# A change to a kernel

A Trainium2 kernel in Tile for eight cores. Each change is traced through the code before it is run; then its result is given, and at the end why.

## The inputs

From the reference program:

~~~python
kernel_name = 'mk_conv_preact_d2_conv_nchw256_746050'
~~~

The reference program's inputs, by name, type and shape, before any split over the cores:

~~~text
x: bfloat16 [8, 256, 128, 128]
L0_conv_Wp: bfloat16 [512, 256]
L0_conv_bp: bfloat16 [512]
L0_conv_Wm: bfloat16 [256, 256]
L0_conv_bm: bfloat16 [256]
L0_conv_alpha: bfloat16 [1]
L0_conv_beta: bfloat16 [1]
L1_conv_w1: bfloat16 [16, 256]
L1_conv_w2: bfloat16 [256, 16]
~~~

## The kernel

This version passes the check below.

~~~python
import numpy as np
from concourse import mybir
import concourse.bass as bass
from concourse.libnrt import get_dma_mask_from_physical, PhysicalAddress, logical_to_physical_core_id
BF = mybir.dt.bfloat16
F32 = mybir.dt.float32
ACTF = mybir.ActivationFunctionType
ALU = mybir.AluOpType
AX = mybir.AxisListType
NARM = 128
def input_shard_spec():
    return {"x": (None, None, ("core_a", "core_b"), "hbm")}
def _phys(arm, rank):
    tgt = arm.logical - arm.logical % 8 + rank
    return logical_to_physical_core_id(tgt, 0 if NARM == 128 else arm.logical // 128, trn_type="TRN2")
def _route(arm, rank):
    dst = logical_to_physical_core_id(arm.logical - arm.logical % 8 + rank, 0, trn_type="TRN2")
    pa = PhysicalAddress.from_phys(dst, node_id=arm.node_id_4)
    return pa, get_dma_mask_from_physical(arm.pa.phys, dst)
def _send(cc, arm, targets, src, sem):
    dsts = []
    for rank, ap in targets:
        pa, mask = _route(arm, rank)
        dsts.append(bass.Dst(ap, rid=pa.rid, pnc=pa.pnc, write_sem=sem.sem if hasattr(sem, "sem") else sem))
    cc.remote_dma_fused([bass.RemoteDMATransfer(dma_engine_mask=mask, src=src, dsts=dsts)])
def kernel(tc, ins, outs):
    from contextlib import ExitStack
    nc = tc.nc
    x, Wp, bp, Wm, bm = (ins[k] for k in ("x", "L0_conv_Wp", "L0_conv_bp", "L0_conv_Wm", "L0_conv_bm"))
    alpha, beta, w1, w2 = (ins[k] for k in ("L0_conv_alpha", "L0_conv_beta", "L1_conv_w1", "L1_conv_w2"))
    out = outs[0]
    NI = 8
    V, A, P, G = nc.vector, nc.scalar, nc.tensor, nc.gpsimd
    groups = [list(range(8))]
    pid = nc.sync.partition_id()
    is0 = nc.sync.snap(pid == 0)
    with ExitStack() as es:
        def pool(name, bufs):
            return es.enter_context(tc.sbuf_pool(name=name, bufs=bufs))
        def ppool(name, bufs):
            return es.enter_context(tc.psum_pool(name=name, bufs=bufs))
        const = pool("const", 1)
        xp = pool("xp", 5)
        ro_p = pool("ro", 2)
        yp_p = pool("yp", 2)
        sq_p = pool("sq", 2)
        bt_p = pool("bt", 7)
        oh_p = pool("oh", 5)
        land_p = pool("land", 3)
        w = pool("w", 2)
        u = pool("u", 1)
        sm = pool("sm", 2)
        ps_sim = ppool("ps_sim", 2)
        ps_bt = ppool("ps_bt", 2)
        ps_mm = ppool("ps_mm", 2)
        ps_ag = ppool("ps_ag", 1)
        ps_s = ppool("ps_s", 1)
        nc.scalar.preload_act_table_set("natural_log_exp_and_others")
        eyeb_np = np.eye(128, dtype=np.float32)
        grp_np = np.kron(np.eye(16), np.ones((8, 8))).astype(np.float32)
        b32_np = np.kron(np.eye(4), np.ones((32, 32))).astype(np.float32)
        cmask_np = np.zeros((128, 2, 2), np.float32)
        for pch in range(128):
            cmask_np[pch, (pch // 32) // 2, (pch // 32) % 2] = 1
        par_np = np.zeros((128, 4), np.float32)
        par_np[0::2, 0] = 1
        par_np[1::2, 1] = 1
        par_np[:, 2:4] = -par_np[:, 0:2]
        ex_np = np.zeros((128, 128), np.float32)
        ex_np[0:16] = grp_np[0:128:8]
        cst = np.concatenate([eyeb_np, grp_np, b32_np, cmask_np.reshape(128, 4), par_np, ex_np], axis=1)
        cst_sb = const.tile([128, 520], F32, name="cst_sb")
        nc.sync.dma_start(out=cst_sb[:], in_=nc.inline_tensor(cst, name="cst_all")[:, :])
        idf = cst_sb[:, 0:128]
        grp = cst_sb[:, 128:256]
        cmask = cst_sb[:, 384:388].rearrange("p (a b) -> p a b", a=2)
        exp16 = cst_sb[0:16, 392:520]
        par = cst_sb[:, 388:392]
        idb = const.tile([128, 128], BF, name="idb")
        V.tensor_copy(out=idb[:], in_=idf)
        b32 = const.tile([128, 128], BF, name="b32")
        V.tensor_copy(out=b32[:], in_=cst_sb[:, 256:384])
        dm = const.tile([128, 2], F32, name="dm")
        dg_np = np.zeros((8, 2), np.float32)
        for r in range(8):
            if r % 2 == r // 4:
                dg_np[r, (r // 2) % 2] = 1
        dgt = nc.inline_tensor(dg_np, name="dgt")
        nc.sync.dma_start(out=dm[:], in_=dgt[bass.ds(pid, 1), :].to_broadcast([128, 2]))
        pv_ = nc.vector.partition_id()
        hb = nc.vector.snap(pv_ % 2)
        hg = nc.gpsimd.snap(nc.gpsimd.partition_id() % 2)
        stg = land_p.tile([128, 7, 1024], BF, name="land")
        wst = stg[:, 0, 0:1024].rearrange("p (g c) -> p g c", g=4)
        nc.scalar.dma_start(out=wst, in_=Wp.rearrange("(g p) c -> p g c", p=128))
        wmst = stg[:, 1, 0:512].rearrange("p (g c) -> p g c", g=2)
        nc.scalar.dma_start(out=wmst, in_=Wm.rearrange("(g p) c -> p g c", p=128))
        w1st = stg[0:16, 2, 0:256]
        nc.scalar.dma_start(out=w1st, in_=w1[:, :])
        w2st = stg[:, 3, 0:32].rearrange("p (g c) -> p g c", g=2)
        nc.scalar.dma_start(out=w2st, in_=w2.rearrange("(g p) c -> p g c", p=128))
        bst = const.tile([128, 2], BF, name="bst")
        nc.scalar.dma_start(out=bst[:], in_=bm.rearrange("(g p) -> p g", p=128))
        bpp_st = const.tile([128, 2], BF, name="bpp_st")
        for fc in range(8):
            nc.scalar.dma_start(out=bpp_st[32 * (fc % 4):32 * (fc % 4) + 32, fc // 4:fc // 4 + 1],
                                in_=bp[64 * fc:64 * fc + 32].rearrange("(p o) -> p o", o=1))
        bpv_st = stg[:, 4, 0:512]
        nc.scalar.dma_start(out=bpv_st, in_=bp.rearrange("(o d) -> o d", o=1).to_broadcast([128, 512]))
        ab_st = const.tile([128, 2], BF, name="ab_st")
        nc.scalar.dma_start(out=ab_st[:, 0:1], in_=alpha.rearrange("(o f) -> o f", o=1).to_broadcast([128, 1]))
        nc.scalar.dma_start(out=ab_st[:, 1:2], in_=beta.rearrange("(o f) -> o f", o=1).to_broadcast([128, 1]))
        bmc = const.tile([128, 2], F32, name="bmc")
        V.tensor_copy(out=bmc[:], in_=bst[:])
        bpp = const.tile([128, 2], F32, name="bpp")
        V.tensor_copy(out=bpp[:], in_=bpp_st[:])
        bpv = const.tile([128, 4, 32], F32, name="bpv")
        bpv5 = bpv_st.rearrange("p (g f t j) -> p g f t j", g=4, f=2, t=2)
        V.tensor_scalar(out=bpv[:], in0=bpv5[:, :, 0, 1, :], scalar1=par[:, 0:1], scalar2=None, op0=ALU.mult)
        V.scalar_tensor_tensor(out=bpv[:], in0=bpv5[:, :, 1, 1, :], scalar=par[:, 1:2], in1=bpv[:], op0=ALU.mult, op1=ALU.add)
        abf = const.tile([128, 2], F32, name="abf")
        V.tensor_copy(out=abf[:], in_=ab_st[:])
        WpT = const.tile([128, 2, 2, 8, 32], BF, name="WpT")
        for g in range(4):
            pt = ps_bt.tile([128, 4, 128], BF, name="bt_ps")
            for a in range(2):
                P.transpose(pt[:, a, :], wst[:, g, 128 * a:128 * a + 128], idb[:])
            for a in range(2):
                for t in range(2):
                    V.tensor_copy(out=WpT[:, a, t, 2 * g:2 * g + 2, :],
                                  in_=pt[:, a, :].rearrange("p (f t j) -> p t f j", f=2, t=2)[:, t])
        WmT = const.tile([128, 2, 256], BF, name="WmT")
        for a in range(2):
            pt = ps_bt.tile([128, 4, 128], BF, name="bt_ps")
            for g in range(2):
                P.transpose(pt[:, g, :], wmst[:, g, 128 * a:128 * a + 128], idb[:])
            V.tensor_copy(out=WmT[:, a, :], in_=pt[:, 0:2, :].rearrange("p g d -> p (g d)"))
        w1T = const.tile([128, 2, 16], F32, name="w1T")
        w2T = const.tile([16, 2, 128], F32, name="w2T")
        pt = ps_bt.tile([128, 4, 128], BF, name="bt_ps")
        for a in range(2):
            P.transpose(pt[:, a, 0:16], w1st[:, 128 * a:128 * a + 128], idb[0:16, 0:16])
            P.transpose(pt[0:16, 2 + a, :], w2st[:, a, :], idb[:])
        V.tensor_copy(out=w1T[:], in_=pt[:, 0:2, 0:16])
        V.tensor_copy(out=w2T[:], in_=pt[0:16, 2:4, :])
        YV, CVS = [], []
        for i in range(5):
            t_ = const.tile([128, 2, 8, 33], BF, name=f"yv{i}")
            G.memset(t_[:, :, :, 32:33], 1.0)
            YV.append(t_)
        for i in range(2):
            t_ = const.tile([128, 4, 33], F32, name=f"cvs{i}")
            G.memset(t_[:, :, 32:33], 1.0)
            CVS.append(t_)
        Tbds = []
        for i in range(2):
            tb = const.tile([128, 4, 2, 32], BF, name=f"tbd{i}")
            G.memset(tb[:], 0.0)
            Tbds.append(tb)
        lnk = const.tile([128, 1], F32, name="lnk")
        V.memset(lnk[:], 10 * float(np.log(2.0)))
        S = {}
        NPIX = 1.0 / (8 * 128 * 128)
        def group_stats(mean, src4, r_):
            V.tensor_scalar(out=mean, in0=src4[:, 0:2], scalar1=NPIX, scalar2=None, op0=ALU.mult)
            t2 = sm.tile([128, 2], F32, name="gs_t2")
            V.scalar_tensor_tensor(out=t2[:], in0=mean, scalar=-1.0, in1=mean, op0=ALU.mult, op1=ALU.mult)
            V.scalar_tensor_tensor(out=t2[:], in0=src4[:, 2:4], scalar=NPIX, in1=t2[:], op0=ALU.mult, op1=ALU.add)
            V.tensor_scalar(out=t2[:], in0=t2[:], scalar1=0.0, scalar2=1e-5, op0=ALU.max, op1=ALU.add)
            A.activation(t2[:], t2[:], ACTF.Ln)
            A.activation(r_, t2[:], ACTF.Exp, scale=-0.5)
        ev = {}
        def at(slot, phase, fn, *args):
            ev.setdefault((slot, phase), []).append((fn, args))
        def load(n):
            d = S[n] = {}
            xt = d["xt"] = xp.tile([128, 2, 2, 1024], BF, name="xt")
            for a in range(2):
                nc.sync.dma_start(out=xt[:, :, a, :], in_=x[n, 128 * a:128 * a + 128].rearrange("p (k h) w -> p k (h w)", k=2))
        def px(n, a, b, ln=512):
            o = b * ln
            return S[n]["xt"][:, o // 1024, a, o % 1024:o % 1024 + ln]
        def p_pool(n, a):
            d = S[n]
            xt = d["xt"]
            if a == 0:
                d["own"] = w.tile([128, 64], F32, name="own")
                d["st1"] = sm.tile([128, 4], F32, name="st1")
            t1 = d["t1", a] = sq_p.tile([128, 4, 256], F32, name="v1a", tag="sq")
            for k in range(2):
                xa = xt[:, k, a, :].rearrange("p (h f) -> p h f", h=2)
                G.tensor_tensor(out=t1[:, 2 * k:2 * k + 2], in0=xa[:, :, 0:256], in1=xa[:, :, 256:512], op=ALU.add)
            G.tensor_tensor(out=t1[:, :, 0:128], in0=t1[:, :, 0:128], in1=t1[:, :, 128:256], op=ALU.add)
            G.tensor_tensor(out=t1[:, :, 0:64], in0=t1[:, :, 0:64], in1=t1[:, :, 64:128], op=ALU.add)
            A.activation(junk[:].rearrange("p (k f) -> p k f", k=2), xt[:, :, a, :], ACTF.Square, accum_out=d["st1"][:, 2 + a:3 + a])
        def p_red(n, a):
            d = S[n]
            V.tensor_reduce(out=d["own"][:, 32 * a:32 * a + 32].rearrange("p (g b) -> p g b", g=4),
                            in_=d.pop(("t1", a))[:, :, 0:64].rearrange("p g (b e) -> p g b e", e=8), axis=AX.X, op=ALU.add)
        def p_stat(n):
            d = S[n]
            own, st = d["own"], d["st1"]
            V.tensor_reduce(out=st[:, 0:2], in_=own[:].rearrange("p (a b) -> p a b", a=2), axis=AX.X, op=ALU.add)
            pss = ps_s.tile([128, 512], F32, name="small")
            P.matmul(pss[0:4, 0:16], lhsT=st[:], rhs=grp[:, 0:128:8], start=True, stop=True)
            pay = d["pay1"] = sm.tile([4, 16], F32, name="pay1")
            V.tensor_copy(out=pay[:], in_=pss[0:4, 0:16])
        def r1(n):
            d = S[n]
            pss = ps_s.tile([128, 512], F32, name="small")
            for R in range(8):
                P.matmul(pss[0:16, 0:4], lhsT=d["every"][:, R, :], rhs=idf[0:4, 0:4], start=(R == 0), stop=(R == 7))
            s4g = d["s4g"] = sm.tile([16, 4], F32, name="s4g")
            V.tensor_copy(out=s4g[:], in_=pss[0:16, 0:4])
            pb = d["pb"] = u.tile([128, 2, 64], BF, name="pb")
            V.tensor_scalar(out=pb[:].rearrange("p a (m s) -> p a m s", m=2), in0=d["pl"][:].rearrange("p m (a s) -> p a m s", a=2), scalar1=1.0 / 64, scalar2=None, op0=ALU.mult)
        def r2(n):
            d = S[n]
            pss = ps_s.tile([128, 512], F32, name="small")
            P.matmul(pss[:, 0:4], lhsT=exp16, rhs=d["s4g"][:], start=True, stop=True)
            s4 = sm.tile([128, 4], F32, name="s4")
            V.tensor_copy(out=s4[:], in_=pss[:, 0:4])
            mean = sm.tile([128, 2], F32, name="mean1")
            rr = d["rr"] = sm.tile([128, 2], F32, name="rr1")
            group_stats(mean[:], s4[:], rr[:])
            mm = d["mm"] = sm.tile([128, 2, 2], BF, name="mm")
            V.tensor_copy(out=mm[:, 0, :], in_=mean[:])
            V.tensor_tensor(out=mm[:, 1, :], in0=mean[:], in1=mm[:, 0, :], op=ALU.subtract)
        def r3(n):
            d = S[n]
            Ws = d["Ws"] = w.tile([128, 2, 512], BF, name="Ws")
            for a in range(2):
                V.tensor_scalar(out=Ws[:, a, :], in0=WpT[:, a].rearrange("p t f j -> p (t f j)"), scalar1=d["rr"][:, a:a + 1], scalar2=None, op0=ALU.mult)
        def r4(n):
            d = S[n]
            Ws, mm, pb = d["Ws"], d["mm"], d["pb"]
            psb = ps_s.tile([128, 512], F32, name="small")
            for g in range(2):
                for a in range(2):
                    P.matmul(psb[:, 2 * g:2 * g + 2], lhsT=Ws[:, a, 128 * g:128 * g + 128], rhs=mm[:, :, a], start=(a == 0 and g == 0), stop=(a == 1), skip_group_check=True)
            for h in range(2):
                for a in range(2):
                    P.matmul(psb[:, 256:512], lhsT=mm[:, h, a:a + 1].to_broadcast([128, 128]), rhs=Ws[:, a, 256:512], start=False, stop=(h == 1 and a == 1), skip_group_check=True)
            bpc = d["bpc"] = sm.tile([128, 2], F32, name="bpc")
            pb2 = psb[:, 0:4].rearrange("p (g h) -> p g h", g=2)
            V.tensor_tensor(out=bpc[:], in0=bpp[:], in1=pb2[:, :, 0], op=ALU.subtract)
            V.tensor_tensor(out=bpc[:], in0=bpc[:], in1=pb2[:, :, 1], op=ALU.subtract)
            bsel = d["bsel"] = w.tile([128, 4, 32], F32, name="bsel")
            pv = psb[:, 256:512].rearrange("p (g f j) -> p g f j", g=4, f=2)
            V.scalar_tensor_tensor(out=bsel[:], in0=pv[:, :, 0, :], scalar=par[:, 2:3], in1=bpv[:], op0=ALU.mult, op1=ALU.add)
            V.scalar_tensor_tensor(out=bsel[:], in0=pv[:, :, 1, :], scalar=par[:, 3:4], in1=bsel[:], op0=ALU.mult, op1=ALU.add)
        def r5(n):
            d = S[n]
            Ws, bpc, pb = d["Ws"], d["bpc"], d["pb"]
            psc = ps_s.tile([128, 512], F32, name="small")
            for g in range(2):
                for a in range(2):
                    P.matmul(psc[:, 64 * g:64 * g + 64], lhsT=Ws[:, a, 128 * g:128 * g + 128], rhs=pb[:, a],
                             start=(a == 0 and g == 0), stop=(a == 1), skip_group_check=True)
            cp = d["cp"] = u.tile([128, 128], F32, name="cp")
            csq = d["csq"] = u.tile([128, 128], BF, name="csq")
            for g in range(2):
                A.activation(cp[:, 64 * g:64 * g + 64], psc[:, 64 * g:64 * g + 64], ACTF.Identity, bias=bpc[:, g:g + 1])
                A.activation(csq[:, 64 * g:64 * g + 64], psc[:, 64 * g:64 * g + 64], ACTF.Square, bias=bpc[:, g:g + 1])
            pbd = d["pbd"] = u.tile([128, 2, 64, 2], BF, name="pbd")
            V.tensor_copy(out=pbd[:], in_=pb[:].rearrange("p a (s o) -> p a s o", o=1).to_broadcast([128, 2, 64, 2]))
        def r6(n):
            d = S[n]
            psn = ps_s.tile([128, 512], F32, name="small")
            P.matmul(psn[:, 0:128], lhsT=b32[:], rhs=d["csq"][:], start=True, stop=True)
            cn = d["cn"] = u.tile([128, 128], F32, name="cn")
            V.tensor_scalar(out=cn[:], in0=psn[:, 0:128], scalar1=1e-24, scalar2=float(2.0 ** 20), op0=ALU.max, op1=ALU.mult)
            A.activation(cn[:], cn[:], ACTF.Ln)
            A.activation(cn[:], cn[:], ACTF.Exp, scale=-0.5, bias=lnk[:])
        def r7(n):
            d = S[n]
            cn, cp = d["cn"], d["cp"]
            V.scalar_tensor_tensor(out=cn[:], in0=cn[:], scalar=abf[:, 0:1], in1=cp[:], op0=ALU.mult, op1=ALU.mult)
            cbd = d["cbd"] = w.tile([128, 2, 2, 64, 2], BF, name="cbd")
            for m in range(2):
                for fp in range(2):
                    A.activation(cbd[:, :, m, :, fp], cn[:].rearrange("p (g s) -> p g s", g=2), ACTF.Copy, scale=cmask[:, m, fp:fp + 1])
        def r8(n):
            d = S[n]
            pbd, Ws = d["pbd"], d["Ws"]
            psv = ps_s.tile([128, 512], F32, name="small")
            for a in range(2):
                P.matmul(psv[:, 0:256], lhsT=pbd[:, a].rearrange("p s o -> p (s o)"), rhs=Ws[:, a, 256:512], start=(a == 0), stop=(a == 1))
            cvs = d["cvs"] = CVS[n % 2]
            pv4 = psv[:, 0:256].rearrange("p (g f j) -> p g f j", g=4, f=2)
            A.activation(cvs[:, :, 0:32], pv4[:, :, 0, :], ACTF.Copy, scale=par[:, 0:1])
            V.scalar_tensor_tensor(out=cvs[:, :, 0:32], in0=pv4[:, :, 1, :], scalar=par[:, 1:2], in1=cvs[:, :, 0:32], op0=ALU.mult, op1=ALU.add)
        def yconv(n, b, g):
            d = S[n]
            if b % 2 == 0 and g == 0:
                d["yp", b // 2] = yp_p.tile([128, 2, 1024], BF, name="yp")
            if g == 0:
                d["ysq", b] = sq_p.tile([128, 2, 512], BF, name="ysq")
            yp, ysq = d["yp", b // 2], d["ysq", b]
            pm = ps_mm.tile([128, 512], F32, name="mm")
            for a in range(2):
                P.matmul(pm[:], lhsT=d["Ws"][:, a, 128 * g:128 * g + 128], rhs=px(n, a, b), start=(a == 0), stop=(a == 1))
            sl = slice(512 * (b % 2), 512 * (b % 2) + 512)
            A.activation(yp[:, g, sl], pm[:], ACTF.Identity, bias=d["bpc"][:, g:g + 1])
            if g == 0:
                V.tensor_tensor(out=ysq[:, g, :], in0=yp[:, g, sl], in1=yp[:, g, sl], op=ALU.mult)
            else:
                A.activation(ysq[:, g, :], pm[:], ACTF.Square, bias=d["bpc"][:, g:g + 1])
        def norm(n, b):
            d = S[n]
            ysq = d.pop(("ysq", b))
            psq = ps_s.tile([128, 512], F32, name="small")
            for q in range(4):
                for g in range(2):
                    P.matmul(psq[:, 8 * q + 4 * g:8 * q + 4 * g + 4], lhsT=ysq[:, g, 128 * q:128 * q + 128], rhs=b32[:, 0:128:32], start=(q == 0 and g == 0), stop=True, skip_group_check=True)
            inv = d["inv", b] = sm.tile([128, 32], F32, name="inv")
            V.tensor_scalar(out=inv[:], in0=psq[:, 0:32], scalar1=1e-24, scalar2=float(2.0 ** 20), op0=ALU.max, op1=ALU.mult)
            A.activation(inv[:], inv[:], ACTF.Ln)
            A.activation(inv[:], inv[:], ACTF.Exp, scale=-0.5, bias=lnk[:])
        def sim(n, t):
            d = S[n]
            q = t % 8
            pq = d["sim", t] = ps_sim.tile([128, 512], F32, name="sim")
            for g in range(2):
                P.matmul(pq[:, 256 * g:256 * g + 256], lhsT=d["yp", t // 8][:, g, 128 * q:128 * q + 128], rhs=d["cbd"][:, g].rearrange("p a s b -> p (a s b)"),
                         start=(g == 0), stop=True, skip_group_check=True)
        def maxeq(n, t):
            d = S[n]
            pq = d.pop(("sim", t))
            if t % 4 == 0:
                d["mx", t // 4] = sm.tile([128, 32], F32, name="mx")
            if t % 2 == 0:
                d["oh", t // 2] = oh_p.tile([128, 2, 512], BF, name="oh")
            mx, oh = d["mx", t // 4], d["oh", t // 2]
            j = 8 * (t % 4)
            V.tensor_reduce(out=mx[:, j:j + 8].rearrange("p (g f) -> p g f", f=2), in_=pq[:].rearrange("p (g s f) -> p g f s", g=4, f=2), axis=AX.X, op=ALU.max)
            mxb = mx[:, j:j + 8].rearrange("p (g o f) -> p g o f", g=4, o=1).to_broadcast([128, 4, 64, 2])
            V.tensor_tensor(out=oh[:, t % 2].rearrange("p (g s f) -> p g s f", g=4, f=2), in0=pq[:].rearrange("p (g s f) -> p g s f", g=4, f=2), in1=mxb, op=ALU.is_equal)
        def yval(n, pr):
            d = S[n]
            yv = d["yv", pr] = YV[(8 * n + pr) % 5]
            pm = ps_mm.tile([128, 512], F32, name="mm")
            for qq in range(2):
                for a in range(2):
                    P.matmul(pm[:, 256 * qq:256 * qq + 256], lhsT=px(n, a, 2 * pr + qq, 128), rhs=d["Ws"][:, a, 256:512],
                             start=(qq == 0 and a == 0), stop=(a == 1), skip_group_check=True)
            A.copy(out=yv[:, :, :, 0:32].rearrange("p t f j -> p (t f) j"), in_=pm[:].rearrange("p (f j) -> p f j", j=32))
        def z1(n, b):
            d = S[n]
            z = d["z", b] = sm.tile([128, 32], F32, name="z")
            V.tensor_tensor(out=z[:], in0=d.pop(("mx", b))[:], in1=d.pop(("inv", b))[:], op=ALU.mult)
            V.tensor_scalar(out=z[:], in0=z[:], scalar1=abf[:, 1:2], scalar2=-80.0, op0=ALU.add, op1=ALU.max)
            A.activation(z[:], z[:], ACTF.Exp, scale=-1.0)
        def z2(n, b):
            d = S[n]
            z = d.pop(("z", b))
            mv = d["mv", b] = sm.tile([128, 32], BF, name="mv")
            V.tensor_scalar(out=z[:], in0=z[:], scalar1=1.0, scalar2=None, op0=ALU.add)
            with nc.allow_low_precision("bf16 weights"):
                V.reciprocal(out=mv[:], in_=z[:])
        def mul(n, pr):
            d = S[n]
            mv = d["mv", pr // 2]
            t2 = pr % 2
            E_ = V
            mvb = mv[:, 16 * t2:16 * t2 + 16].rearrange("p (g o f) -> p g o f", g=8, o=1).to_broadcast([128, 8, 64, 2])
            ov = d["oh", pr][:].rearrange("p t (g s f) -> p (t g) s f", g=4, f=2)
            E_.tensor_tensor(out=ov, in0=ov, in1=mvb, op=ALU.mult)
        def scat(n, t):
            d = S[n]
            pr = t // 2
            if t == 0:
                d["pag"] = ps_ag.tile([128, 4, 66], F32, name="pag")
            if t % 2 == 0:
                d["pbt"] = ps_bt.tile([128, 8, 128], BF, name="bt_ps")
            if t % 4 == 0:
                d["BT", t // 4] = bt_p.tile([128, 4, 512], BF, name="BT")
            pag, pbt, oh, yv = d["pag"], d["pbt"], d["oh", pr], d["yv", pr]
            for g in range(4):
                lw = oh[:, t % 2, 128 * g:128 * g + 128]
                P.matmul(pag[:, g, :], lhsT=lw, rhs=yv[:, t % 2, 2 * g:2 * g + 2, :].rearrange("p f j -> p (f j)"),
                         start=(t == 0 and g == 0), stop=(t == 15), skip_group_check=True)
                P.transpose(pbt[:, 2 * g + t % 2, :], lw, idb[:])
            if t % 2 == 1:
                d.pop(("oh", pr)), d.pop(("yv", pr))
                BT = d["BT", t // 4]
                A.copy(out=BT[:, :, 256 * (pr % 2):256 * (pr % 2) + 256], in_=pbt[:].rearrange("p (g t) l -> p g (t l)", g=4))
            if t == 15:
                part = d["part"] = u.tile([128, 4, 33], F32, name="part")
                V.tensor_scalar(out=part[:], in0=pag[:, :, 0:33], scalar1=par[:, 0:1], scalar2=None, op0=ALU.mult)
                V.scalar_tensor_tensor(out=part[:], in0=pag[:, :, 33:66], scalar=par[:, 1:2], in1=part[:], op0=ALU.mult, op1=ALU.add)
        def d1(n):
            d = S[n]
            part, l2, cvs = d["part"], d["l2"], d["cvs"]
            tot = d["tot"] = u.tile([128, 4, 33], F32, name="tot")
            V.tensor_tensor(out=tot[:], in0=part[:], in1=cvs[:], op=ALU.add)
            V.tensor_tensor(out=tot[:], in0=tot[:], in1=l2[:], op=ALU.add)
            rc = sm.tile([128, 4], F32, name="rc")
            V.reciprocal(out=rc[:], in_=tot[:, :, 32])
            V.tensor_tensor(out=tot[:, :, 0:32], in0=tot[:, :, 0:32], in1=rc[:].rearrange("p (g o) -> p g o", o=1).to_broadcast([128, 4, 32]), op=ALU.mult)
            V.tensor_tensor(out=tot[:, :, 0:32], in0=tot[:, :, 0:32], in1=d["bsel"][:], op=ALU.add)
            tb = Tbds[n % 2]
            for f in range(2):
                A.activation(tb[:, :, f, :], tot[:, :, 0:32], ACTF.Copy, scale=par[:, f:f + 1])
        def d3(n):
            d = S[n]
            tb = Tbds[n % 2]
            ptt = ps_bt.tile([128, 8, 128], BF, name="bt_ps")
            for i in range(2):
                P.transpose(ptt[:, i, :], tb[:, 2 * i:2 * i + 2].rearrange("p g f j -> p (g f j)"), idb[:])
            Tt = d["Tt"] = u.tile([128, 2, 128], BF, name="Tt")
            V.tensor_copy(out=Tt[:], in_=ptt[:, 0:2, :])
        def d4(n):
            d = S[n]
            Tt = d["Tt"]
            Gs = d["Gs"] = u.tile([128, 4, 256], BF, name="Gs", tag="gs")
            for gg in range(2):
                sl = slice(64 * gg, 64 * gg + 64)
                pg = ps_mm.tile([128, 512], F32, name="mm")
                for g2 in range(2):
                    P.matmul(pg[:, 256 * g2:256 * g2 + 256], lhsT=Tt[sl, g2, :], rhs=WmT[sl, g2, :], start=(g2 == 0), stop=True, skip_group_check=True)
                A.copy(out=Gs[:, gg::2, :], in_=pg[:].rearrange("p (g d) -> p g d", g=2))
        def dconv(n, c):
            d = S[n]
            Gs = d["Gs"]
            b, a = c // 2, c % 2
            if c == 0:
                d["sa"] = sm.tile([128, 2, 4], F32, name="sa")
                d["st2"] = sm.tile([128, 6], F32, name="st2")
                d["trc"] = sm.tile([128, 2, 2], F32, name="trc")
            xv = px(n, a, b)
            BT = d["BT", b]
            pm = ps_mm.tile([128, 512], F32, name="mm")
            act = True
            for g in range(4):
                P.matmul(pm[:], lhsT=Gs[:, g, 128 * a:128 * a + 128], rhs=BT[:, g, :], start=(g == 0), stop=(g == 3 and not act))
            acc = d["sa"][:, a, b:b + 1]
            if act:
                P.matmul(pm[:], lhsT=idb[:], rhs=xv, start=False, stop=True)
                A.activation(xv, pm[:], ACTF.Identity, bias=bmc[:, a:a + 1], accum_out=acc)
            else:
                V.scalar_tensor_tensor(out=xv, in0=pm[:], scalar=bmc[:, a:a + 1], in1=xv, op0=ALU.add, op1=ALU.add, accum_out=acc)
        def d5(n, a):
            d = S[n]
            xt, st, trc = d["xt"], d["st2"], d["trc"]
            A.activation(junk[:].rearrange("p (k f) -> p k f", k=2), xt[:, :, a, :], ACTF.Square, accum_out=st[:, 2 + a:3 + a])
            base = xt[:, 0, a, :]
            tmp = sm.tile([128, 2, 2], F32, name="dtmp")
            for k in range(2):
                cand = bass.AP(tensor=base.tensor, offset=base.offset + 2048 * k + 16 * k, ap=[base.ap[0], [32, 2], [65, 16]])
                V.tensor_reduce(out=tmp[:, k, :], in_=cand, axis=AX.X, op=ALU.add)
            V.tensor_tensor(out=trc[:, a, :], in0=tmp[:, 0, :], in1=tmp[:, 1, :], op=ALU.add)
        def d6(n):
            d = S[n]
            st, trc = d["st2"], d["trc"]
            V.tensor_reduce(out=st[:, 0:2], in_=d["sa"][:], axis=AX.X, op=ALU.add)
            V.tensor_tensor(out=trc[:], in0=trc[:], in1=dm[:].rearrange("p (o k) -> p o k", o=1).to_broadcast([128, 2, 2]), op=ALU.mult)
            V.tensor_reduce(out=st[:, 4:6], in_=trc[:], axis=AX.X, op=ALU.add)
            pss = ps_s.tile([128, 512], F32, name="small")
            P.matmul(pss[0:6, 0:128], lhsT=st[:], rhs=idf, start=True, stop=True)
            pay = d["pay2"] = u.tile([6, 128], F32, name="pay2")
            V.tensor_copy(out=pay[:], in_=pss[0:6, 0:128])
        def f1(n):
            d = S[n]
            pss = ps_s.tile([128, 512], F32, name="small")
            for R in range(8):
                P.matmul(pss[:, 0:6], lhsT=d["every2"][:, R, :], rhs=idf[0:6, 0:6], start=(R == 0), stop=(R == 7))
            s6 = d["s6"] = sm.tile([128, 6], F32, name="s6")
            V.tensor_copy(out=s6[:], in_=pss[:, 0:6])
        def f2(n):
            d = S[n]
            s6 = d["s6"]
            psg = ps_s.tile([128, 512], F32, name="small")
            P.matmul(psg[:, 0:4], lhsT=grp, rhs=s6[:, 0:4], start=True, stop=True)
            mean = d["mean2"] = sm.tile([128, 2], F32, name="mean2")
            rr = d["rr2"] = sm.tile([128, 2], F32, name="rr2")
            group_stats(mean[:], psg, rr[:])
        def f3(n):
            d = S[n]
            s6, mean, rr = d["s6"], d["mean2"], d["rr2"]
            yc = sm.tile([128, 2], F32, name="yc")
            V.scalar_tensor_tensor(out=yc[:], in0=s6[:, 4:6], scalar=1.0 / 128, in1=mean[:], op0=ALU.mult, op1=ALU.subtract)
            V.tensor_tensor(out=yc[:], in0=yc[:], in1=rr[:], op=ALU.mult)
            psh = ps_s.tile([128, 512], F32, name="small")
            for a in range(2):
                P.matmul(psh[0:16, 0:1], lhsT=w1T[:, a, :], rhs=yc[:, a:a + 1], start=(a == 0), stop=(a == 1))
            h = d["h"] = sm.tile([16, 1], F32, name="h")
            V.tensor_scalar(out=h[:], in0=psh[0:16, 0:1], scalar1=0.0, scalar2=None, op0=ALU.max)
        def f4(n):
            d = S[n]
            psz = ps_s.tile([128, 512], F32, name="small")
            for a in range(2):
                P.matmul(psz[:, a:a + 1], lhsT=w2T[:, a, :], rhs=d["h"][:], start=(a == 0), stop=True, skip_group_check=True)
            sg = d["sg"] = sm.tile([128, 2], F32, name="sg")
            V.tensor_scalar(out=sg[:], in0=psz[:, 0:2], scalar1=-1.0, scalar2=80.0, op0=ALU.mult, op1=ALU.min)
            A.activation(sg[:], sg[:], ACTF.Exp)
        def f5(n):
            d = S[n]
            xt, sg, rr, mean = d["xt"], d["sg"], d["rr2"], d["mean2"]
            V.tensor_scalar(out=sg[:], in0=sg[:], scalar1=1.0, scalar2=None, op0=ALU.add)
            V.reciprocal(out=sg[:], in_=sg[:])
            V.tensor_tensor(out=sg[:], in0=sg[:], in1=rr[:], op=ALU.mult)
            Ac = sm.tile([128, 2], F32, name="Ac")
            V.tensor_scalar(out=Ac[:], in0=sg[:], scalar1=1.0, scalar2=None, op0=ALU.add)
            Bc = sm.tile([128, 2], F32, name="Bc")
            V.scalar_tensor_tensor(out=Bc[:], in0=sg[:], scalar=-1.0, in1=mean[:], op0=ALU.mult, op1=ALU.mult)
            sx = d["sx"] = u.tile([128, 2, 1024], BF, name="sx")
            ro = d["ro"] = ro_p.tile([128, 2, 16, 128], BF, name="ro")
            xm = xt[:].rearrange("p k a f -> p (k a f)")
            for a in range(2):
                V.tensor_scalar(out=sx[:, a, :], in0=xm[:, bass.ds(2048 * (1 - hb) + 1024 * a, 1024)], scalar1=Ac[:, a:a + 1], scalar2=Bc[:, a:a + 1], op0=ALU.mult, op1=ALU.add)
            for a in range(2):
                E_ = V if n == NI - 1 else G
                hq = hb if n == NI - 1 else hg
                E_.tensor_scalar(out=ro[:, a, :, bass.ds(64 * hq, 64)], in0=xm[:, bass.ds(2048 * hq + 1024 * a, 1024)].rearrange("p (r c) -> p r c", c=64), scalar1=Ac[:, a:a + 1], scalar2=Bc[:, a:a + 1], op0=ALU.mult, op1=ALU.add)
        def f6(n):
            d = S[n]
            E_, hq = (V, hb) if n == NI - 1 else (G, hg)
            E_.tensor_copy(out=d["ro"][:].rearrange("p a r c -> p (a r) c")[:, :, bass.ds(64 * (1 - hq), 64)], in_=d["rx"][:].rearrange("p a (r c) -> p (a r) c", c=64))
        blk = {}
        def enter(B):
            outs_, bid = [], 0
            its = sorted(comms[B])
            for kind, n, j in its:
                d = S[n]
                if kind == "E1":
                    d["every"] = u.tile([4, 8, 16], F32, name="every1")
                    d["pl"] = u.tile([128, 2, 64], F32, name="pl")
                    outs_ += [d["every"][:], d["pl"][:]]
                elif kind == "E2":
                    d["l2"] = u.tile([128, 4, 33], F32, name="l2")
                    outs_.append(d["l2"][:])
                elif kind == "E3":
                    d["every2"] = u.tile([6, 8, 128], F32, name="every2")
                    outs_.append(d["every2"][:])
                elif kind == "E5":
                    d["rx"] = u.tile([128, 2, 1024], BF, name="rx")
                    outs_.append(d["rx"][:])
                else:
                    d["land", j] = land_p.tile([128, 7, 1024], BF, name="land")
                    outs_.append(d["land", j][:])
            ns = len(its) + sum(k == "E1" for k, _, _ in its)
            cm = tc.collective(replica_groups=groups, shared_outs=outs_, sems=ns, stream="s%d" % (B // 4 % 2), alternate_barrier_sems=True)
            blk[B] = (cm, cm.__enter__(), its)
        def body(B):
            cm, cc, its = blk.pop(B)
            si = iter(cc.sems)
            sems = {it: [next(si) for _ in range(2 if it[0] == "E1" else 1)] for it in its}
            for it in its:
                kind, n, j = it
                if kind in ("E1", "E3"):
                    d = S[n]
                    ev_, pay = (d["every"], d["pay1"]) if kind == "E1" else (d["every2"], d["pay2"])
                    inc = cc.remote_dma_broadcast_einops(ev_[:], pay[:], remote_sem=sems[it][0], repeat="R p f -> S p R f")
                    cc.wait_inc(sems[it][0], inc, acquire=[ev_[:]])
            p2p = [it for it in its if it[0] != "E3"]
            if p2p:
                for arm in tc.SwitchCoreId([mybir.EngineType.Pool], n=NARM):
                    r = arm.logical % 8
                    sent = False
                    for it in p2p:
                        kind, n, j = it
                        d = S[n]
                        sem = sems[it][-1]
                        if kind == "E1":
                            m = (r // 2) % 2
                            G.tensor_copy(out=d["pl"][:, m, :], in_=d["own"][:])
                            _send(cc, arm, [(r ^ 2, d["pl"][:, m, :])], d["own"][:], sem)
                            sent = True
                        elif kind == "E2":
                            _send(cc, arm, [(r ^ 2, d["l2"][:])], d["part"][:], sem)
                            sent = True
                        elif kind == "E5":
                            _send(cc, arm, [(r ^ 1, d["rx"][:])], d["sx"][:], sem)
                            sent = True
                        elif r != 0:
                            src = d["ro"][:, j // 2].rearrange("p r c -> p (r c)")[:, 1024 * (j % 2):1024 * (j % 2) + 1024]
                            _send(cc, arm, [(0, d["land", j][:, r - 1, :])], src, sem)
                            sent = True
                    if not sent:
                        cc.wait_entry_barrier(synchronizes=[S[n]["land", j][:] for k, n, j in p2p])
                    if r == 0:
                        for it in p2p:
                            if it[0] == "E4":
                                cc.wait_inc(sems[it][0], 80, acquire=[S[it[1]]["land", it[2]][:]])
            for it in p2p:
                d = S[it[1]]
                if it[0] != "E4":
                    cc.wait_inc(sems[it][-1], 16, acquire=[d[{"E1": "pl", "E2": "l2", "E5": "rx"}[it[0]]][:]])
            cm.__exit__(None, None, None)
        def store(n, j):
            d = S[n]
            a, h = j // 2, j % 2
            o = out[n, 128 * a:128 * a + 128].rearrange("p (r h f) w -> p r h (f w)", r=8, h=2)
            nc.sync.dma_start(out=o[:, 0, h, :], in_=d["ro"][:, a].rearrange("p r c -> p (r c)")[:, 1024 * h:1024 * h + 1024], cond=is0)
            for r in range(1, 8):
                nc.sync.dma_start(out=o[:, r, h, :], in_=d["land", j][:, r - 1, :], cond=is0)
            if j == 3:
                S.pop(n)
        junk = const.tile([128, 2048], BF, name="junk")
        comms = {}
        def comm(B, *it):
            comms.setdefault(B, []).append(it)
        for n in range(NI):
            T = 16 * n
            at(T - 28 if n >= 2 else -30 + n, 9, load, n)
            for a in range(2):
                at(T - 26 + 2 * a, 3, p_pool, n, a)
                at(T - 24 + 2 * a, 0, p_red, n, a)
            at(T - 22, 0, p_stat, n)
            comm(T - 18, "E1", n, 0)
            for s_, r_ in zip((-14, -12, -11, -9, -8, -7, -5, -4), (r1, r2, r3, r4, r5, r6, r7, r8)):
                at(T + s_, 7, r_, n)
            for c in range(8):
                at(T - 6 + 2 * c, 3, yconv, n, c // 2, c % 2)
            for b, s_ in enumerate((-1, 3, 7, 11)):
                at(T + s_, 4, norm, n, b)
            for t in range(16):
                at(T + t - 1, 1, sim, n, t)
                at(T + t, 2, maxeq, n, t)
                at(T + 5 + t, 6, scat, n, t)
            for pr in range(8):
                at(T + 2 * pr + 2, 5, yval, n, pr)
                at(T + 4 * (pr // 2) + 4 + pr % 2, 5, mul, n, pr)
            for b in range(4):
                at(T + 4 * b + 3, 5, z1, n, b)
                at(T + 4 * b + 4, 0, z2, n, b)
            comm(T + 22, "E2", n, 0)
            at(T + 25, 0, d1, n)
            at(T + 26, 7, d3, n)
            at(T + 27, 7, d4, n)
            for c in range(8):
                at(T + 28 + c, 3, dconv, n, c)
            at(T + 35, 8, d5, n, 0)
            at(T + 36, 8, d5, n, 1)
            at(T + 37, 8, d6, n)
            comm(T + 42, "E3", n, 0)
            at(T + 45, 7, f1, n)
            at(T + 46, 0, f2, n)
            at(T + 46, 7, f3, n)
            at(T + 47, 0, f4, n)
            at(T + 47, 7, f5, n)
            comm(T + 50, "E5", n, 0)
            at(T + 53, 7, f6, n)
            for j in range(4):
                comm(T + 54 + 4 * j, "E4", n, j)
                at(T + 57 + 4 * j, 9, store, n, j)
        for B in comms:
            at(B - 2, 9, enter, B)
            at(B, 9, body, B)
        with tc.manual_schedule(engines={mybir.EngineType.Pool, mybir.EngineType.SP}):
            for key in sorted(ev):
                for fn, args in ev[key]:
                    fn(*args)
~~~

## The check

Each version is built for the chip and then run in the instruction-level simulator with its race detector on. The run must end, and the outputs must be finite and agree with the reference within bounds. A version can fail by a data race, a semaphore race, a deadlock, NaN or inf, wrong values, a read of memory that it has not written, or a refusal by the build. The simulator fills memory that was never written with NaN and refuses most reads of bytes that still belong to an earlier tile. Tile gives a tile its slot at its first write; tiles of one tag take their slots in the order in which the code first writes them, while other ready work may be reordered; a deadlock over slots is found when the kernel is built. The race detector takes semaphore waits and drains, with what follows from them, as order. Queue order serves between TensorE's matmuls and transposes, except in the row-tile case below; on another engine it does not order a compute instruction's write after an earlier compute instruction's read, whatever the distance. It also counts as data races, when nothing orders them, two engines on one PSUM bank and 32-partition quadrant, reads included; two matmuls from different row tiles of one tiling mode into one bank and quadrant; and two Pool instructions in which different Q7 cores both read or both write the same 16 partitions, the cores being counted from each operand's start partition. A wait on an engine's compute instruction covers its earlier compute instructions. Most reads of SBUF or PSUM bytes last written under another tensor's name are refused, padding included.

## Change 1, to the kernel above

~~~diff
--- before.py
+++ after.py
@@ -48,6 +48,7 @@
         oh_p = pool("oh", 5)
         land_p = pool("land", 3)
         w = pool("w", 2)
+        w3 = pool("w3", 3)
         u = pool("u", 1)
         sm = pool("sm", 2)
         ps_sim = ppool("ps_sim", 2)
@@ -245,7 +246,7 @@
             pb2 = psb[:, 0:4].rearrange("p (g h) -> p g h", g=2)
             V.tensor_tensor(out=bpc[:], in0=bpp[:], in1=pb2[:, :, 0], op=ALU.subtract)
             V.tensor_tensor(out=bpc[:], in0=bpc[:], in1=pb2[:, :, 1], op=ALU.subtract)
-            bsel = d["bsel"] = w.tile([128, 4, 32], F32, name="bsel")
+            bsel = d["bsel"] = w3.tile([128, 4, 32], F32, name="bsel")
             pv = psb[:, 256:512].rearrange("p (g f j) -> p g f j", g=4, f=2)
             V.scalar_tensor_tensor(out=bsel[:], in0=pv[:, :, 0, :], scalar=par[:, 2:3], in1=bpv[:], op0=ALU.mult, op1=ALU.add)
             V.scalar_tensor_tensor(out=bsel[:], in0=pv[:, :, 1, :], scalar=par[:, 3:4], in1=bsel[:], op0=ALU.mult, op1=ALU.add)
@@ -648,7 +649,7 @@
         for B in comms:
             at(B - 2, 9, enter, B)
             at(B, 9, body, B)
-        with tc.manual_schedule(engines={mybir.EngineType.Pool, mybir.EngineType.SP}):
+        with tc.manual_schedule():
             for key in sorted(ev):
                 for fn, args in ev[key]:
                     fn(*args)
~~~

### Trace

1. The hunks in order.
   - Hunk 1 adds SBUF pool `w3`, 3 buffers.
   - Hunk 2 moves `bsel` ([128,4,32] F32, 512 B per partition) from `w` (2 slots) to `w3` (3 slots). No operand changes.
   - Hunk 3 replaces `tc.manual_schedule(engines={Pool, SP})` by `tc.manual_schedule()`. Read as all engines, PE, ACT and DVE now also keep the order of `sorted(ev)`. No semaphore, bank or index is touched.

2. Space, per partition, tiles rounded up to 32 B.
   - const 19072, xp 40960, ro 16384, yp 8192, sq 12288 (`sq` 8192, `ysq` 4096).
   - bt 28672, oh 10240, land 43008, w without `bsel` 6656, w3 1536, u 20064, sm 2368.
   - The sum is 209440 B. The Trainium skill's SBUF page leaves about 208 KiB after the descriptor scratch. Growth is 512 B and about 3,400 B remain.

3. `bsel`: could a fixed DVE order block on its slot? `r4` writes it at T-9 and `d1` reads it at T+25. With T=16n, writes fall at -9, 7, 23, 39. Tile 2 at slot 23 precedes the read of tile 0 at 25, so two buffers would block DVE ahead of its own reader. With three, tile 3 is first written at 39, after 25; for n=7 the write is 103 and the read 137, with tile 4 read at 89. The second operand write and the `d1` read go through `d["bsel"]`, so the name is consistent.

4. Does another tag have the same inversion, now that ACT, PE and DVE cannot move ahead? Long lives first.
   - `xt` (5): last use `f5` at T+47; the load of n+5 is at T+52.
   - `Ws` (2): T-11 to `yval` pr 7 at T+16; n+2 writes at T+21.
   - `cbd` (2): T-5 to `sim` 15 at T+14; n+2 at T+27.
   - `bpc` (2): T-9 to T+8; n+2 at T+23.
   - `BT` (7): block 0 is written at T+6 and read to T+29; seven allocations later is block 3 of n+1, T+34. Block 3 ends at T+35; its successor is at T+46.
   - `ro` (2): T+47 to the store at T+69; n+2 at T+79.

5. Tight rotating tags.
   - `yp`: half 0 runs T-6 to T+6, half 1 T+2 to T+14; the next half 0 starts at T+10.
   - `ysq`: T-6+4b to T-1+4b; b+2 starts at T+2+4b.
   - `inv`: b runs T-1+4b to T+3+4b phase 5; b+1 starts at T+3+4b phase 4, using slot two; b+2 at T+7+4b.
   - `oh` (5): T+2pr to T+2pr+6; pr+5 starts at T+2pr+10.
   - `sq`: a=1 begins at T-24 phase 3, after the a=0 reduction at phase 0.

6. Single-buffer `u`: `pb` T-14 to T-8, next T+2; `pbd` T-8 to T-4, next T+8; `part` T+20 to T+25, next T+36; `Gs` T+27 to T+35, next T+43; `sx` T+47 to T+50, next T+63. Receive tiles enter two slots early: `l2` T+20 to T+25, next T+36; `every2` T+40 to T+45, next T+56; `land` (3) enters T+52+4j, is stored at T+57+4j, and is reused at T+64+4j. All close.

7. PSUM. `sim` t starts at T+t-1 and is reduced at T+t phase 2; t+2 starts at T+t+1, within two banks. `pag` ends at T+20 and restarts at T+21 phase 6. `pbt` spans two slots with one spare bank for `d3`. Every `small` and `mm` tile is evacuated inside its own function, so one bank of `ps_s` suffices. Total 2+2+2+1+1 = 8 banks.

8. Fixed const tiles: could order expose a clobber? `CVS[n%2]` is rewritten at T+28, after `d1` at T+25; `YV` repeats five pairs, ten slots, later, against a last read at T+2pr+6. `Tbds` lives T+25 to T+26. Code order is unchanged, so values follow the same dependences.

9. Cross-core cycle: Pool and SP orders were already fixed. `body` E1 at T-18 needs `own` and `pay1` from T-24 to T-22; E2 at T+22 needs `part` from T+20; E3 at T+42 needs `pay2` from T+37; E5 at T+50 needs `sx` from T+47. Every wait looks backwards in the one order all cores share.

10. Weighing: no new operand, race or bank pairing appears. The riskiest access is the `r4` write of `bsel` n+2 ahead of `d1` of n, closed by `w3 = pool("w3", 3)`. What remains is the narrow space margin and the default meaning of `manual_schedule()`, whose definition is not printed. A pass is forecast.

Verdict before the run: it passes the check (chance of passing: 88 in 100).

### Result

The version passed the check.

## Why change 1 passed

A near version deadlocked:

~~~text
concourse.bass_interp.DeadlockException: Deadlock detected!
Tile xt_4073 (needed by I-4074, InstDMACopy from kernel.py::179) is waiting for a slot of tag 'xt' (without tag= or offset=, a tile's tag is its name) of pool 'xp' (bufs=5); all of that tag's slots are held by xt_1054, xt_1845, xt_256, xt_259, xt_2861.
Tile bsel_2079 (needed by I-2080, InstTensorScalarPtr from kernel.py::250) is waiting for a slot of tag 'bsel' (without tag= or offset=, a tile's tag is its name) of pool 'w' (bufs=2); all of that tag's slots are held by bsel_1155, bsel_601.
[cut]
~~~

From that version to this one:

~~~diff
--- before.py
+++ after.py
@@ -49,4 +49,5 @@
         land_p = pool("land", 3)
         w = pool("w", 2)
+        w3 = pool("w3", 3)
         u = pool("u", 1)
         sm = pool("sm", 2)
@@ -246,5 +247,5 @@
             V.tensor_tensor(out=bpc[:], in0=bpp[:], in1=pb2[:, :, 0], op=ALU.subtract)
             V.tensor_tensor(out=bpc[:], in0=bpc[:], in1=pb2[:, :, 1], op=ALU.subtract)
-            bsel = d["bsel"] = w.tile([128, 4, 32], F32, name="bsel")
+            bsel = d["bsel"] = w3.tile([128, 4, 32], F32, name="bsel")
             pv = psb[:, 256:512].rearrange("p (g f j) -> p g f j", g=4, f=2)
             V.scalar_tensor_tensor(out=bsel[:], in0=pv[:, :, 0, :], scalar=par[:, 2:3], in1=bpv[:], op0=ALU.mult, op1=ALU.add)
~~~

The weak place is the third `bsel` tile. `r4` allocates and writes `bsel` at T-9 (T = 16n), and `d1` reads it at T+25. So the tiles of n = 0, 1, 2 are written at slots -9, 7 and 23, while `d1` of n=0 runs at slot 25. When DVE keeps code order, two slots are full when DVE reaches the third write, and the read that would free one stands behind it on the same engine.

The near version shows this: `bsel_2079` waits in pool `w` (bufs=2), whose slots are held by `bsel_601` and `bsel_1155`. The `xt_4073` wait is likely a consequence, since `f5` of n=0 at slot 47 lies behind the blocked DVE.

`w3 = pool("w3", 3)` together with `w3.tile([128, 4, 32], F32, name="bsel")` gives that tile a free slot; the fourth is written at 39, after the read at 25. In the kernel before the change, two slots were enough because `manual_schedule` listed only Pool and SP, so `d1` could be placed ahead of the later `r4` write.

The deciding rule, that a tile takes its slot at its first write in code order, comes from the check's description and is confirmed by the message.

On a chip. No chip run of this version is shown, and a pass in the simulator leaves that open.

The trace in hindsight. The forecast was right. Step 3 decided it: writes at -9, 7, 23 and 39 against the read at 25 show that two buffers block and three do not. The near run confirms that inversion. Recounting the space sum (209440 B, about 3,400 B left), the slot lives and the eight banks gives the same numbers.

One slip: step 3 says "The second operand write and the `d1` read go through `d["bsel"]`". The second write in `r4` uses the local name, `out=bsel[:]`; only `d1` reads `d["bsel"]`. Both name the same tile, so the conclusion stands.

Steps 1 and 10 rest on a guess at the unprinted default of `manual_schedule()`; the near run's deadlock fits DVE being held in order. The result settles the doubt about the space margin in the build.

To carry over. When an engine's order is fixed to code order, compare, for each rotating tag, the slot of the (bufs+1)-th first write with the last reads of the tiles before it; a write that comes while all of that tag's slots are held, ahead of the reads on the same engine that would free one, deadlocks, and another buffer is one cure.
